# A change to a kernel

A Trainium2 kernel in raw Bass. Each change is traced through the code before it is run; then its result is given, and at the end why.

## The inputs

From the reference program:

~~~python
kernel_name = 'mk_prb_d1_jaxref_r4_fb2474'
_drawn_inputs = setup_inputs
def setup_inputs(seed: int=0):
    np.random.seed(seed)
    _w = jnp.asarray
    def _L0_attn_setup():
        import jax, jax.numpy as jnp
        import numpy as np
        B, S, E = (2, 512, 256)
        H, D = (16, 64)
        def _attention(q, k, v):
            dtype = q.dtype
            logits = jnp.einsum('bqhd,bkhd->bhqk', q.astype(jnp.float32), k.astype(jnp.float32))
            logits = logits / jnp.sqrt(jnp.float32(q.shape[-1]))
            mask = jnp.tril(jnp.ones((q.shape[1], q.shape[1]), dtype=jnp.bool_))
            neg = jnp.asarray(-0.7 * jnp.finfo(logits.dtype).max, dtype=logits.dtype)
            logits = jnp.where(mask, logits, neg)
            probs = jax.nn.softmax(logits, axis=-1).astype(dtype)
            return jnp.einsum('bhqk,bkhd->bqhd', probs, v)
        key = jax.random.key(seed)
        k1, k2, k3 = jax.random.split(key, 3)
        x = jax.random.normal(k1, (B, S, E), dtype=jnp.float32)
        w_qkv = jax.random.normal(k2, (E, H, 3 * D), dtype=jnp.float32) * 0.01
        w_out = jax.random.normal(k3, (H, D, E), dtype=jnp.float32) * 0.01
        return {'x': x, 'w_qkv': w_qkv, 'w_out': w_out}
    _L0_attn_in = _L0_attn_setup()
    def _L0_ffn_setup():
        import jax, jax.numpy as jnp
        import numpy as np
        E = 8
        K = 2
        CAP_FACTOR = 1.0
        key = jax.random.key(seed)
        k0, k1, k2, k3 = jax.random.split(key, 4)
        B, S, M, H = (4, 512, 256, 1024)
        x = jax.random.normal(k0, (B, S, M), jnp.float32)
        wg = jax.random.normal(k1, (M, E), jnp.float32) * 0.02
        w1 = jax.random.normal(k2, (E, M, H), jnp.float32) * 0.02
        b1 = jnp.zeros((E, H), jnp.float32)
        w2 = jax.random.normal(k3, (E, H, M), jnp.float32) * 0.02
        b2 = jnp.zeros((E, M), jnp.float32)
        return {'x': x, 'wg': wg, 'w1': w1, 'b1': b1, 'w2': w2, 'b2': b2}
    _L0_ffn_in = _L0_ffn_setup()
    _d = {'L0_attn_x': _L0_attn_in['x'], 'L0_attn_w_qkv': _L0_attn_in['w_qkv'], 'L0_attn_w_out': _L0_attn_in['w_out'], 'L0_ffn_wg': _L0_ffn_in['wg'], 'L0_ffn_w1': _L0_ffn_in['w1'], 'L0_ffn_b1': _L0_ffn_in['b1'], 'L0_ffn_w2': _L0_ffn_in['w2'], 'L0_ffn_b2': _L0_ffn_in['b2']}
    _x0 = _d['L0_attn_x']
    _d['L0_attn_x'] = jax.random.normal(jax.random.fold_in(jax.random.key(seed), 1), (8, 1024, 256), dtype=_x0.dtype)
    del _x0
    return _d
def setup_inputs(seed=0):
    import zlib
    import numpy as np
    out = dict(_drawn_inputs(seed))
    spreads = {'L0_ffn_b1': (0.0, 0.308), 'L0_ffn_b2': (0.0, 0.1)}
    factors = {'L0_attn_w_qkv': 8.0, 'L0_attn_w_out': 8.0}
    for name, (base, spread) in spreads.items():
        noise = np.random.default_rng([zlib.crc32(name.encode()), seed]).standard_normal(out[name].shape)
        drawn = base * np.exp(spread * noise) if base else spread * noise
        out[name] = jnp.asarray(drawn.astype(out[name].dtype))
    for name, factor in factors.items():
        out[name] = (out[name] * factor).astype(out[name].dtype)
    return out
~~~

## The kernel

This version passes the check below. Parts that the changes do not touch are left out, as marked.

~~~python
from contextlib import ExitStack
import numpy as np
import concourse.bass as bass
from concourse import mybir
F32, F32R, BF16 = mybir.dt.float32, mybir.dt.float32r, mybir.dt.bfloat16
U32 = mybir.dt.uint32
ALU, ACT, AX = mybir.AluOpType, mybir.ActivationFunctionType, mybir.AxisListType
P = 128
BATCH, SEQ, MODEL = 8, 1024, 256
TOKENS = BATCH * SEQ
TILES = TOKENS // P
MC = MODEL // P
HEADS, HDIM = 16, 64
PAIRS = HEADS // 2
QT = SEQ // P
# ... lines 16 to 22 left out
class Count:
    def __init__(self, sem, per, start=0):
        self.sem, self.per, self.start = sem, per, start
    def at(self, n, k):
        return n * self.per + (self.start + k)
# ... lines 28 to 47 left out
def layernorm_and_router(nc, k, x, wg, xn_dram, logits):
    UT = 4
    UNITS = TILES // UT
# ... lines 51 to 55 left out
    with ExitStack() as c:
        sb = lambda n, s, d=F32: c.enter_context(nc.sbuf_tensor(n, s, d))
        ps = lambda n, s: c.enter_context(nc.psum_tensor(n, s, F32))
        sem = lambda n: c.enter_context(nc.semaphore(n))
# ... lines 60 to 78 left out
        back, kept = Count(sem("s_gt"), 1), Count(sem("s_gtc"), 1)
# ... lines 80 to 102 left out
        def _(e):
# ... lines 104 to 116 left out
            def invert(n):
                ts = of_pair(n)
                e.wait_ge(rooted.sem, rooted.at(n, 1))
                e.reciprocal(guess[:], root[:, ts]).then_inc(refine.sem, 1)
# ... lines 121 to 123 left out
                e.scalar_tensor_tensor(sq[:], mv[:, ts, 1], EPS, sq[:], ALU.add, ALU.mult).then_inc(refine.sem, 1)
                e.wait_ge(refine.sem, refine.at(n, 3))
                e.tensor_scalar(sq[:], sq[:], -0.5, 1.5, ALU.mult, ALU.add).then_inc(refine.sem, 1)
# ... lines 127 to 145 left out
        def _(e):
# ... lines 147 to 158 left out
            def keep(u):
                e.wait_ge(back.sem, back.at(u, 1))
# ... lines 161 to 174 left out
        def _(e):
# ... lines 176 to 195 left out
            def turn(u):
# ... lines 197 to 199 left out
                e.transpose(pG[u % 2][:].rearrange("p t c -> p (t c)"), lT[u % 2][:], k["ident"][:]).then_inc(back.sem, 1)
# ... lines 201 to 210 left out
def route(nc, k, logits, pick, slot_token, prefetch, biases, round_first):
    E = EXPERTS
    SLOT_TILES = SLOTS // P
    with ExitStack() as c:
        sb = lambda n, s, d=F32: c.enter_context(nc.sbuf_tensor(n, s, d))
        sem = lambda n: c.enter_context(nc.semaphore(n))
# ... lines 217 to 228 left out
        GT = 2
        GROUPS, MARKS, RING = TILES // GT, GT * TOPK, 4
        column = sb("column", [P, MARKS, P])
        slot_low = sb("slot_low", [P, TILES, TOPK])
        slot_high = sb("slot_high", [P, TILES, TOPK])
# ... lines 234 to 236 left out
        pD, pN = (c.enter_context(nc.psum_tensor(n, [P, TOPK, E, TILES], F32)) for n in ("pD", "pN"))
# ... lines 238 to 251 left out
        def _(e):
            small = {"allow_small_or_imprecise_dtypes": True}
            e.iota(ramp[:], [[0, TILES], [-1, E]], base=E, channel_multiplier=0, **small).then_inc(s_iota, 1)
            e.iota(column[:], [[0, MARKS], [1, P]], base=0, channel_multiplier=0, **small)
            e.iota(token[:], [[P, TILES]], base=0, channel_multiplier=1, **small).then_inc(s_iota, 1)
            biases(e)
        @block.vector
        def _(e):
# ... lines 260 to 268 left out
            chain(e.tensor_reduce(tot[:], ex[:], AX.X, ALU.add))
            chain(e.reciprocal(mx[:], tot[:]))
            chain(e.tensor_tensor(score[:], ex[:], wide(mx[:]), ALU.mult))
            e.wait_ge(s_iota, 1)
            for j in range(TOPK):
# ... lines 274 to 278 left out
                if j == 0:
                    e.wait_ge(s_hot, 1)
                    chain(e.scalar_tensor_tensor(score[:], hot[:, j], -4.0, score[:], ALU.mult, ALU.add))
            chain(e.tensor_tensor(tot[:], top[:, 0, :], top[:, 1, :], ALU.add))
            chain(e.reciprocal(mx[:], tot[:]))
# ... lines 284 to 286 left out
            for j in range(TOPK):
                for x in range(E):
                    init = 0.0 if j == 0 else run[:, 0, x, TILES - 1:TILES]
                    ins = e.tensor_tensor_scan(run[:, j, x, :], pN[:, j, x, :], zeros[:], init, ALU.add, ALU.add)
                chain(ins)
            chain(e.tensor_tensor(rank[:], run[:], pD[:], ALU.add))
# ... lines 293 to 295 left out
            chain(e.tensor_reduce(pos[:], rank[:].rearrange("p j e t -> p j t e"), AX.X, ALU.add))
            chain(e.tensor_scalar(val[:], pos[:], float(CAP), None, ALU.is_lt))
            chain(e.tensor_tensor(pos[:], pos[:], val[:], ALU.mult))
            chain(e.scalar_tensor_tensor(col[:], down[:], -float(CAP), pos[:], ALU.mult, ALU.add))
            row = pick[:, :, 0:TOPK].rearrange("p t j -> p j t")
            chain(e.tensor_scalar(row, col[:], float(E * CAP), None, ALU.add))
# ... lines 302 to 306 left out
            chain(e.scalar_tensor_tensor(high[:], high[:], 1.0, val[:], ALU.add, ALU.mult))
            chain(e.tensor_scalar(slot_high[:].rearrange("p t j -> p j t"), high[:], 1.0, None, ALU.subtract))
            def marks(i, first):
                for b in range(RING):
# ... lines 311 to 314 left out
                    for slot, at, done_ in ((slot_high, at_high, high_), (slot_low, at_low, low_)):
                        e.tensor_tensor(at[b][:], column[:], slot[:, bass.ds(g * GT, GT), :].rearrange("p t (j o) -> p (t j) o", o=1).to_broadcast([P, MARKS, P]),
# ... lines 317 to 324 left out
        def _(e):
# ... lines 326 to 329 left out
            def puts(i, first):
                for b in range(RING):
# ... lines 332 to 337 left out
                    for t in range(GT):
                        ms = slice(t * TOPK, (t + 1) * TOPK)
                        ins = e.activation(put[b][:, ms, :], at_high[b][:, ms, :], ACT.Copy,
                                           scale=token[:, bass.ds(g * GT + t, 1)])
# ... lines 342 to 346 left out
        def _(e):
# ... lines 348 to 354 left out
            def add(i, first, last):
# ... lines 356 to 363 left out
            add(0, True, False)
            with e.Fori(1, GROUPS // RING - 1) as i:
                add(i, False, False)
            add(GROUPS // RING - 1, False, True)
def weight_loads(nc, ctx, w1, b1, w2):
    sb = lambda n, s, d=F32: ctx.enter_context(nc.sbuf_tensor(n, s, d))
    t = {"w1r": sb("w1r", [P, MC, HIDDEN]), "w2r": sb("w2r", [P, HC, MODEL]), "b1r": sb("b1r", [EXPERTS * HC, P]),
         "w1h0": sb("w1h0", [P, MC, HIDDEN], F32R), "w2h0": sb("w2h0", [P, HC, MODEL], F32R),
         "rows": ctx.enter_context(nc.sbuf_tensor("rows", [P, 1], U32)),
         **{n: ctx.enter_context(nc.semaphore(n)) for n in ("s_wload", "s_b1", "s_whi", "s_rows")}}
# ... lines 374 to 381 left out
    def biases(e):
        e.iota(t["rows"][:], [[0, 1]], base=0, channel_multiplier=1).then_inc(t["s_rows"], 1)
        e.wait_ge(t["s_rows"], 1)
        e.indirect_dma_start(t["b1r"][:], None, b1.rearrange("e (h p) -> (e h) p", p=P),
                             bass.IndirectOffsetOnAxis(ap=t["rows"][0:EXPERTS * HC, 0:1], axis=0)).then_inc(t["s_b1"], 16)
    return t, first, biases, round_first
class Start:
    TILES = QT + 1
    def __init__(self, nc, ctx, w_qkv, xn_dram):
        sb = lambda n, s, d=F32: ctx.enter_context(nc.sbuf_tensor(n, s, d))
        sem = lambda n: ctx.enter_context(nc.semaphore(n))
# ... lines 393 to 398 left out
        self.pr = [sb(f"pr{i}", [P, SEQ]) for i in range(-(-self.TILES // self.per))]
# ... lines 400 to 406 left out
        self.s_w, self.s_whi, self.s_wlo, self.s_late = (sem(f"s_start_{n}") for n in ("w", "whi", "wlo", "late"))
        self.s_xn = [sem(f"s_start_xn{i}") for i in range(len(self.pr))]
        self.s_yst = [sem(f"s_yst{i}") for i in range(4)]
    def load(self, e):
# ... lines 411 to 413 left out
        for i, room in enumerate(self.pr):
            n = min(self.per, self.TILES - self.per * i)
# ... lines 416 to 435 left out
def experts(nc, k, xn_dram, slot_token, raw, w1, w2, b2, y_dram, start_of_next):
# ... lines 437 to 439 left out
    GT = GS // P
    with ExitStack() as c:
        sb = lambda n, s, d=F32: c.enter_context(nc.sbuf_tensor(n, s, d))
        ps = lambda n, s: c.enter_context(nc.psum_tensor(n, s, F32))
        sem = lambda n: c.enter_context(nc.semaphore(n))
# ... lines 445 to 466 left out
        wlo = Count(sem("s_wlo"), 2)
# ... lines 468 to 491 left out
        def _(e):
            def load_w(x, q):
                e.dma_start(w1r[:], row(w1v, x).rearrange("e p c h -> (e p) c h")).then_inc(wload.sem, 16)
                e.dma_start(w2r[:], row(w2v, x).rearrange("e p c h -> (e p) c h")).then_inc(wload.sem, 16)
                e.dma_start(b2c[q][:], row(b2, x).to_broadcast([P, MODEL])).then_inc(wload.sem, 16)
            e.dma_start(b2c[0][:], b2[0:1].to_broadcast([P, MODEL])).then_inc(wload.sem, 16)
            def body(i, first, last):
                for par in range(2):
                    x = 2 * i + par
                    for g in range(PER):
                        sg, q = PER * x + g, g % 2
                        if g == 0 and not (last and par == 1):
                            e.wait_ge(wlo.sem, wlo.at(x, 2))
# ... lines 505 to 514 left out
                            load_w(x + 1, 1 - par)
                        if last and par == 1 and g == 1:
                            start_of_next.load(e)
                        for t in range(GT):
                            if first and par == 0 and g == 0:
                                continue
# ... lines 521 to 563 left out
        def _(e):
            def rows(sg, half, q, first=False):
# ... lines 566 to 573 left out
            def up(sg, par, q, hc, first):
# ... lines 575 to 579 left out
                ws = slice(hc * P, (hc + 1) * P)
# ... lines 581 to 587 left out
            def down(sg, par, q, t, first):
# ... lines 589 to 592 left out
                ts_ = slice(t * P, (t + 1) * P)
# ... lines 594 to 600 left out
            rows(0, 0, 0, True)
            e.wait_ge(s_b1c0, 1)
            def body(i, first, last):
                for par in range(2):
                    x = 2 * i + par
                    for g in range(PER):
                        sg = PER * x + g
                        start = first and par == 0 and g == 0
                        for hc in range(HC):
                            if g == 0 and hc == 0:
                                e.wait_ge(wlo.sem, wlo.at(x, 1))
                            up(sg, par, g % 2, hc, start)
                            if hc == 2 and not (last and par == 1 and g == PER - 1):
                                rows(sg + 1, i * PER + (par * PER + g + 1) // 2, (g + 1) % 2)
                            if g == 1 and hc == 1:
                                e.wait_ge(wlo.sem, wlo.at(x, 2))
# ... lines 617 to 623 left out
        def _(e):
            def rows(sg, q, first=False):
# ... lines 626 to 633 left out
            rows(0, 0, True)
            def body(i, first, last):
                for par in range(2):
# ... lines 637 to 640 left out
                    for g in range(PER):
                        sg, q = PER * x + g, g % 2
                        start = first and par == 0 and g == 0
                        for hc in range(HC):
# ... lines 645 to 652 left out
                            if hc == 2 and not (last and par == 1 and g == PER - 1):
                                rows(sg + 1, (g + 1) % 2, start)
            loop(e, body)
        @block.vector
        def _(e):
            def rows(sg, q):
# ... lines 659 to 662 left out
            def split(x, q, j):
                raw, hi, lo = ((w1r, w1h[q], w1l[q]), (w2r, w2h[q], w2l[q]))[j]
                e.wait_ge(whi.sem, whi.at(x, j + 1))
                e.tensor_tensor(lo[:], raw[:], hi[:].bitcast(F32), ALU.subtract).then_inc(wlo.sem, 1)
            def down(sg, par, t, first):
# ... lines 668 to 672 left out
                e.tensor_tensor(yb[t][:], pY[t % 2][:], b2c[par][:], ALU.add).then_inc(yv.sem, 1)
            split(0, 0, 0)
            split(0, 0, 1)
            rows(0, 0)
            def body(i, first, last):
                for par in range(2):
                    x = 2 * i + par
                    for g in range(PER):
                        sg, q = PER * x + g, g % 2
                        start = first and par == 0 and g == 0
                        for hc in range(HC):
# ... lines 684 to 686 left out
                            if hc == 2 and not (last and par == 1 and g == PER - 1):
                                rows(sg + 1, (g + 1) % 2)
# ... lines 689 to 695 left out
def attention_and_sum(nc, k, x, xn_dram, w_qkv, w_out, pick, y_dram, out, start):
    UNITS = BATCH * PAIRS
    HALF = 512
    HT = HALF // P
    GQ = 2 * P
    GROUPS = SEQ // GQ
    AHEAD = Start.TILES
    VW = 4 * HDIM
    BL = 32
    QUARTERS = P // BL
    ROUNDS = [(3, 2), (4, 1), (5, 0), (6,), (7,)]
# ... lines 707 to 712 stand in the diff
    OFFSET = {3: 0, 2: HALF, 4: 0, 1: HALF + 2 * P, 5: 0, 0: HALF + 2 * P, 6: 0, 7: 0}
    width = lambda i: (i + 1) * P
    multiplied_width = {0: 2 * P, 4: 6 * P}
    room = lambda n, i: (len(ROUNDS) * n + ROUND_OF[i]) % RING
    column = lambda n, i, h: 4 * room(n, i) + 2 * ROUNDS[ROUND_OF[i]].index(i) + h
# ... lines 718 to 742 stand in the diff
    def run_at(n, s):
        for j, (later, step) in enumerate(RUN_STEP):
# ... lines 745 to 759 stand in the diff
    class Pieces:
        def __init__(self, sem_, own):
            self.sem, self.value, at = sem_, {}, 0
            for n in range(-1, UNITS + 1):
                for _, p in pieces(n):
                    at += own(p)
                    self.value[n, p] = at
        def at(self, n, name):
            return self.value[n, name]
    with ExitStack() as c:
        sb = lambda n, s, d=F32: c.enter_context(nc.sbuf_tensor(n, s, d))
        ps = lambda n, s: c.enter_context(nc.psum_tensor(n, s, F32))
        sem = lambda n: c.enter_context(nc.semaphore(n))
        two = lambda f: [f(i) for i in range(2)]
        qh, ql = (sb(n, [P, SEQ], F32R) for n in ("qh", "ql"))
        kh, kl = ([two(lambda i: sb(f"{n}f{i}", [P, HALF], F32R)), [sb(f"{n}s", [P, HALF], F32R)] * 2] for n in ("kh", "kl"))
        vv = two(lambda i: sb(f"vv{i}", [P, QT, VW]))
        pT = [sb(f"pT{g}", [P, 2, 2 * g + 2, GQ]) for g in range(GROUPS)]
        sq = {g: sb(f"squares{g}", [P, QUARTERS, 4, 2 * g + 2, BL]) for g in (2, 3)}
        wide = {g: pT[g][:].rearrange("p h k q -> p (h k q)").rearrange("p (a x r) -> p a x r", x=4, a=QUARTERS) for g in (2, 3)}
        pr = start.pr + [sb(f"pr{i}", [P, SEQ]) for i in range(len(start.pr), 2 * RING)]
        negm, rsum, rinv = (sb(n, [P, 4 * RING]) for n in ("negm", "rsum", "rinv"))
        late = start.late
        oh, ol = (sb(f"o{n}", [P, 2 * GQ], F32R) for n in "hl")
        xnh, xnl = (sb(f"xn{n}", [P, 2 * QT, MC, P], F32R) for n in "hl")
# ... lines 785 to 787 left out
        res = sb("res", [P, QT, MODEL])
# ... lines 789 to 792 left out
        banks = [ps(f"W{i}", [P, HALF])[:] for i in range(3)]
        work_bank = lambda name: banks[BANK_OF.get(name, 0)]
# ... lines 795 to 804 left out
        with ExitStack() as pre:
# ... lines 806 to 808 left out
            raw_xn = [pr[t // CT][:, t % CT * MODEL:(t % CT + 1) * MODEL] for t in range(AHEAD)]
# ... lines 810 to 815 left out
            def _(e):
                for t in range(AHEAD):
# ... lines 818 to 824 left out
            def _(e):
                for t in range(AHEAD):
# ... lines 827 to 829 left out
            def _(e):
                for t in range(AHEAD):
                    e.wait_ge(s_hi, t + 1)
                    e.tensor_tensor(flat(xnl[:, t]), bank[t % 4][:, 0:MODEL], flat(xnh[:, t]).bitcast(F32),
                                    ALU.subtract).then_inc(s_lo, 1)
            @block.gpsimd
            def _(e):
# ... lines 837 to 846 stand in the diff
        act = Pieces(sem("s_act"), by_act)
        dve = Pieces(sem("s_dve"), by_dve)
        wload, wvload = Count(sem("s_wload_a"), 32), Count(sem("s_wvload"), 32)
        wscaled = Count(sem("s_wscaled"), 1)
        whi, wlo = (Count(sem(f"s_{n}_a"), MC) for n in ("whi", "wlo"))
# ... lines 852 to 857 left out
        summed = Count(sem("s_summed"), 1)
        block = c.enter_context(nc.Block())
        back = lambda n, s, d: (n, s - d) if s >= d else (n - 1, s - d + STEPS)
# ... lines 861 to 866 stand in the diff
        @block.sync
        def _(e):
            def load_w(m):
                for c_ in range(MC):
                    e.dma_start(wr[:, 2 * c_:2 * c_ + 2], wv[m % PAIRS][:, c_, :, 0:2 * HDIM]).then_inc(wload.sem, 16)
            def load_wv(m):
                for c_ in range(MC):
                    e.dma_start(wvr[:, c_], wvv[m % (PAIRS // 2)][:, c_, :, 2 * HDIM:]).then_inc(wvload.sem, 16)
            def place(n, g):
# ... lines 876 to 882 stand in the diff
                e.wait_ge(dve.sem, dve.at((b + 1) * PAIRS, f"o{g}"))
                e.dma_start(outv[:, b, 2 * g:2 * g + 2], res[:, 2 * g:2 * g + 2]).then_inc(stored[g].sem, 16)
            def refill(b, g):
                if b > 0:
                    e.wait_ge(stored[g].sem, stored[g].at(b - 1, 16))
                e.dma_start(res[:, 2 * g:2 * g + 2], xv[:, b, 2 * g:2 * g + 2]).then_inc(rload[g].sem, 16)
            load_w(1)
            load_wv(1)
            for n in range(UNITS):
                b, u = n // PAIRS, n % PAIRS
                if n + AHEAD < TILES:
                    if n > 0:
                        e.wait_ge(filled.sem, filled.at(n - 1, "xn"))
                    e.dma_start(xnt[:], xnv[n + AHEAD]).then_inc(xload.sem, 16)
                if n == 0:
# ... lines 898 to 916 stand in the diff
                    e.wait_ge(wvlo.sem, wvlo.at(n // 2, MC))
                    load_wv(n // 2 + 2)
                if b > 0 and u == 0:
                    store(b - 1, 3)
                    refill(b, 3)
            for g in range(GROUPS):
                store(BATCH - 1, g)
            for g in range(GROUPS):
                e.wait_ge(stored[g].sem, stored[g].at(BATCH - 1, 16))
        @block.tensor
# ... lines 927 to 935 stand in the diff
                    for ws, xs in ((wh, xnh), (wh, xnl), (wl, xnh)):
                        ins = e.matmul(W, ws[:, 2 * m + of_k], xs[:, t0:t0 + HT, m, :],
                                       start=(i == 0), stop=(i == 3 * MC - 1))
                        i += 1
                return ins
            def values_of(n, name):
# ... lines 942 to 945 left out
                t0 = (2 * pair // PAIRS) % 2 * QT + 2 * i
                for t in range(2):
                    terms = [(xs, ws, m) for m in range(MC) for xs, ws in ((xnh, wvh), (xnh, wvl), (xnl, wvh))]
                    for j, (xs, ws, m) in enumerate(terms):
                        ins = e.matmul(W[:, t * VW:(t + 1) * VW], xs[:, t0 + t, m, :], ws[:, m, :],
                                       start=(j == 0), stop=(j == len(terms) - 1))
                return ins
            def turn_xn(n):
                W = work_bank("xn")
# ... lines 955 to 958 left out
            def out_project(n, name):
                W, g, of = work_bank(name), int(name[1]), n - 1
                if of == 0 and g == 0:
                    e.wait_ge(s_wolo, 1)
                e.wait_ge(olo.sem, olo.at(of, RUN_OF[g] + 1))
                for t in range(2):
                    ts_ = slice(g % 2 * GQ + t * P, g % 2 * GQ + (t + 1) * P)
                    for i, (os_, ws) in enumerate(((oh, woh), (oh, wol), (ol, woh))):
                        ins = e.matmul(W[:, t * MODEL:(t + 1) * MODEL], os_[:, ts_], ws[:, of % PAIRS, :],
                                       start=(i == 0), stop=(i == 2))
                return ins
# ... lines 970 to 976 stand in the diff
                        ins = e.transpose(W[:, at * P:(at + 1) * P], room_of(unit, i, h)[:, cols], k["ident"][:])
                        at += 1
                return ins
            def work(n, name):
                same = [(m, p) for m in (n - 1, n) if m >= -1 for _, p in pieces(m) if BANK_OF.get(p, 0) == BANK_OF[name]]
                same = same[:same.index((n, name))]
                if same:
                    m, p = same[-1]
                    if by_act(p):
                        e.wait_ge(act.sem, act.at(m, p))
                    if by_dve(p):
                        e.wait_ge(dve.sem, dve.at(m, p))
                if name[0] == "p":
                    ins = project(n, name)
                elif name[0] == "v":
                    ins = values_of(n, name)
                elif name == "xn":
                    ins = turn_xn(n)
                elif name[0] == "t":
                    ins = turn_p(n, name)
                else:
                    ins = out_project(n, name)
# ... lines 999 to 1007 stand in the diff
                for i in ROUNDS[r]:
                    off, w = OFFSET[i], multiplied_width.get(i, width(i))
                    for f in range(-(-w // HALF)):
                        cols = min(HALF, w - f * HALF)
                        for j, (t, u) in enumerate(terms):
                            for h in range(2):
                                hs = slice(h * HDIM, (h + 1) * HDIM)
                                ins = e.matmul(S[h][:, off + f * HALF:off + f * HALF + cols], t[hs, i * P:(i + 1) * P],
                                               u[f][n % 2][hs, 0:cols], start=(j == 0), stop=(j == len(terms) - 1))
                                if (f + 1) * HALF >= w and j == len(terms) - 1:
                                    ins.then_inc(score.sem, 1)
            def values(n, j):
                groups = RUN_GROUPS[j]
# ... lines 1021 to 1027 stand in the diff
                            e.wait_ge(act.sem, act.at(m, name))
                        else:
                            e.wait_ge(dve.sem, dve.at(m, name))
                if j == 0:
                    e.wait_ge(act.sem, act.at(n // 2 * 2 - 1, "v1"))
                    if n > 0:
                        e.wait_ge(olo.sem, olo.at(n - 1, RUNS))
                else:
                    e.wait_ge(act.sem, act.at(n // 2 * 2, "v1"))
                    e.wait_ge(olo.sem, olo.at(n, j))
                for g in groups:
                    KT, o0 = 2 * g + 2, g % 2 * GQ
                    for kt in range(KT):
                        a = P if kt == KT - 1 else 0
                        for h in range(2):
                            hs = slice(h * HDIM, (h + 1) * HDIM)
                            vs = slice(n % 2 * P + h * HDIM, n % 2 * P + (h + 1) * HDIM)
                            turned_p = wide_of(g, h, kt, a // P) if in_squares(n, 2 * g) else pT[g][:, h, kt, a:GQ]
                            ins = e.matmul(O[hs, o0 + a:o0 + GQ], vv[n // 2 % 2][:, kt, vs], turned_p,
                                           start=(kt == 0), stop=(kt == KT - 1))
                ins.then_inc(pv.sem, 1)
            for _, name in pieces(-1):
                work(-1, name)
            for n, s in ALL + END:
                if n < UNITS and s % SUB == 0:
                    scores(n, s // SUB)
                for name in names_at(n, s):
                    work(n, name)
                if run_at(n, s):
                    values(*run_at(n, s))
        def keep(e, n, name):
            at = 0
            for i, h, k0, blocks in TURNS[name]:
# ... lines 1061 to 1066 left out
        def _(e):
            def softmax(n, j):
                i, h = ORDER[j]
                c0, p = column(n, i, h), room_of(n, i, h)[:, OFFSET[i]:OFFSET[i] + width(i)]
                e.wait_ge(negmax.sem, negmax.at(n, j + 1))
                e.activation(p, p, ACT.Exp, bias=negm[:, c0:c0 + 1], scale=-1.0, accum_out=rsum[:, c0:c0 + 1]).then_inc(expd.sem, 1)
            def work(n, name):
                W = work_bank(name)
                e.wait_ge(filled.sem, filled.at(n, name))
                if name == "xn":
                    ins = e.activation(xnh[:, (n + AHEAD) % (2 * QT)].rearrange("p m c -> p (m c)"), W[:, 0:MODEL], ACT.Copy)
                elif name[0] == "v":
                    i, pair = int(name[1]) + 2 * ((n + 1) % 2), (n + 1) // 2
                    if pair >= 2:
                        e.wait_ge(pv.sem, pv.at(2 * pair - 3, RUNS))
                    ins = e.activation(flat(vv[pair % 2][:, 2 * i:2 * i + 2, :]), W, ACT.Copy)
                elif name[0] == "t":
                    unit, g = min(n, UNITS - 1), TURNS[name][0][0] // 2
                    if unit > 0:
                        e.wait_ge(pv.sem, pv.at(unit - 1, RUN_OF[g] + 1))
# ... lines 1087 to 1093 stand in the diff
                e.wait_ge(pv.sem, pv.at(n, j + 1))
                if j == 0 and n > 0:
                    e.wait_ge(filled.sem, filled.at(n, "o3"))
                if j > 0:
                    e.wait_ge(filled.sem, filled.at(n + 1, f"o{j - 1}"))
                cols = slice(0, 2 * GQ) if j == 0 else slice((j - 1) * GQ, j * GQ)
                e.activation(oh[:, cols], O[:, cols], ACT.Copy).then_inc(ohi.sem, 1)
            for _, name in pieces(-1):
                work(-1, name)
# ... lines 1103 to 1111 stand in the diff
        @block.vector
        def _(e):
            def row_min(n, j):
                i, h = ORDER[j]
                r, off, w, c0 = ROUND_OF[i], OFFSET[i], width(i), column(n, i, h)
                if i == ROUNDS[r][0]:
                    m, q = (n, r - RING) if r >= RING else (n - 1, r - RING + len(ROUNDS))
                    if m >= 0:
                        for of in ROUNDS[q]:
                            if in_squares(m, of):
# ... lines 1122 to 1136 stand in the diff
                    e.wait_ge(act.sem, act.at(n, name))
                else:
                    e.wait_ge(filled.sem, filled.at(n, name))
                if name == "xn":
                    slot = (n + AHEAD) % (2 * QT)
                    ins = e.tensor_tensor(xnl[:, slot].rearrange("p m c -> p (m c)"), W[:, 0:MODEL],
                                          xnh[:, slot].rearrange("p m c -> p (m c)").bitcast(F32), ALU.subtract)
                elif name[0] == "o":
                    g, of = int(name[1]), n - 1
                    if of % PAIRS == 0:
                        e.wait_ge(rload[g].sem, rload[g].at(of // PAIRS, 16))
                    if of % QT // 2 == g:
                        e.wait_ge(summed.sem, summed.at(of, 1))
                    r = flat(res[:, 2 * g:2 * g + 2, :])
                    ins = e.tensor_tensor(r, W, r, ALU.add)
                elif name[0] == "t":
                    e.wait_ge(pv.sem, pv.at(UNITS - 2, RUN_OF[TURNS[name][0][0] // 2] + 1))
# ... lines 1154 to 1160 stand in the diff
            def square(n, i, h):
# ... lines 1162 to 1169 stand in the diff
            def run(n, j):
                cols = slice(0, 2 * GQ) if j == 0 else slice((j - 1) * GQ, j * GQ)
                e.wait_ge(ohi.sem, ohi.at(n, j + 1))
                e.tensor_tensor(ol[:, cols], O[:, cols], oh[:, cols].bitcast(F32), ALU.subtract).then_inc(olo.sem, 1)
            for _, name in pieces(-1):
                if by_dve(name):
# ... lines 1176 to 1209 stand in the diff
                for c_ in range(MC):
                    e.tensor_tensor(wl_[c_], wr_[c_], wh_[c_].bitcast(F32), ALU.subtract).then_inc(wlo.sem, 1)
            def split_wv(m):
                e.wait_ge(wvload.sem, wvload.at(m, 32))
                e.wait_ge(filled.sem, filled.at(2 * m, "v1"))
                for c_ in range(MC):
                    e.tensor_scalar(wvh[:, c_], flat(wvr[:, c_]), 1.0, 1.0, ALU.mult, ALU.mult).then_inc(wvhi.sem, 1)
# ... lines 1217 to 1229 stand in the diff
                e.tensor_copy(sel[:], pick[:, m, :]).then_inc(picked.sem, 1)
            def fetch(m, j):
                e.wait_ge(picked.sem, picked.at(m, 1))
                if m == 0 and j == 0:
# ... lines 1234 to 1237 left out
            def weigh(m):
# ... lines 1239 to 1242 left out
            def add(m):
                e.wait_ge(sum1.sem, sum1.at(m, 1))
                e.tensor_tensor(yg[0][:], yg[0][:], yg[1][:], ALU.add).then_inc(sum2.sem, 1)
            def total(m):
                e.wait_ge(sum2.sem, sum2.at(m, 1))
                g = m % QT // 2
                if m % QT == 0:
                    e.wait_ge(rload[g].sem, rload[g].at(m // QT, 16))
                else:
                    e.wait_ge(dve.sem, dve.at(m, f"o{g}"))
                r = res[:, m % QT, :]
# ... lines 1254 to 1268 stand in the diff
                    elif name == "split_w" and n + 1 < UNITS:
# ... lines 1270 to 1287 stand in the diff
    with ExitStack() as c:
        k = constants(nc, c)
        pick = c.enter_context(nc.sbuf_tensor("pick", [P, TILES, 4], U32))
        start = Start(nc, c, w_qkv, xn_dram)
        with ExitStack() as c1:
            slot_token = c1.enter_context(nc.sbuf_tensor("slot_token", [P, SLOTS // P], U32))
            raw, first_weights, biases, round_first = weight_loads(nc, c1, w1, b1, w2)
            with ExitStack() as c2:
                logits = c2.enter_context(nc.sbuf_tensor("logits", [P, TILES, EXPERTS], F32))
# ... lines 1297 to 1314 left out
~~~

## The check

Each version is built for the chip and then run in the instruction-level simulator with its race detector on. The run must end, and the outputs must be finite and agree with the reference within bounds. A version can fail by a data race, a semaphore race, a deadlock, NaN or inf, wrong values, a read of memory that it has not written, or a refusal by the build. The simulator fills memory that was never written with NaN and refuses most reads of bytes that still belong to an earlier tile.

## Change 1, to the kernel above

~~~diff
--- before.py
+++ after.py
@@ -707,6 +707,7 @@
     SUB, RING = 4, 3
     STEPS = SUB * len(ROUNDS)
     ORDER = [(i, h) for rows in ROUNDS for i in rows for h in range(2)]
+    SCALE_ORDER = [(i, h) for rows in ROUNDS for i in (rows if 0 not in rows else rows[::-1]) for h in range(2)]
     PLACE = {row: j for j, row in enumerate(ORDER)}
     FIRST = [sum(2 * len(rows) for rows in ROUNDS[:r]) for r in range(len(ROUNDS) + 1)]
     ROUND_OF = {i: r for r, rows in enumerate(ROUNDS) for i in rows}
@@ -718,25 +719,29 @@
     SQUARED = [4, 5, 6, 7]
     in_squares = lambda n, i: i in SQUARED and n < UNITS - 1
     TURNS = {"t30": [(3, 0, 0, 4)], "t31": [(3, 1, 0, 4)], "t20": [(2, 0, 0, 3)], "t21": [(2, 1, 0, 3)],
-             "t10": [(1, 0, 0, 2), (0, 0, 0, 1)], "t11": [(1, 1, 0, 2), (0, 1, 0, 1)]}
+             "t1": [(1, 0, 0, 2), (1, 1, 0, 2)], "t0": [(0, 0, 0, 1), (0, 1, 0, 1)]}
     TURNS |= {f"t{i}{h}{c}": [(i, h, c * HT, min(HT, i + 1 - c * HT))] for i in SQUARED for c in range(-(-(i + 1) // HT)) for h in range(2)}
-    STEP_OF = {"p2": 0, "p3": 1, "o0": 2,
-               "o1": 4, "v0": 5,
-               "t30": 8, "t31": 8, "o2": 9, "t20": 10, "t21": 10,
-               "v1": 12, "p0": 13, "t10": 14, "t11": 14,
-               "p1": 16, "o3": 17, "xn": 18}
-    BANK_OF = {"p2": 0, "p3": 1, "o0": 2,
-               "o1": 0, "v0": 1,
-               "t30": 2, "t31": 0, "o2": 1, "t20": 2, "t21": 0,
-               "v1": 1, "p0": 2, "t10": 0, "t11": 1,
-               "p1": 0, "o3": 2, "xn": 1}
+    STEP_OF = {"v0": 0, "xn": 1,
+               "t30": 4, "t31": 4, "o0": 5,
+               "t20": 8, "t21": 8, "o1": 9, "v1": 9, "p1": 10, "o2": 11,
+               "p0": 12, "t1": 13,
+               "t0": 16, "p2": 16, "p3": 17, "o3": 18}
+    ACT_STEP = {"v0": 2, "xn": 2, "t30": 4, "t31": 4, "t20": 8, "t21": 8, "v1": 10, "p1": 12,
+                "p0": 12, "t1": 13, "t0": 16, "p2": 17, "p3": 18}
+    DVE_STEP = {"xn": 3, "o0": 6, "o1": 10, "p1": 12, "o2": 12, "p0": 15, "p2": 19, "p3": 19, "o3": STEPS + 2}
+    BANK_OF = {"v0": 0, "xn": 1,
+               "t30": 2, "t31": 0, "o0": 1,
+               "t20": 2, "t21": 0, "o1": 1, "v1": 2, "p1": 0, "o2": 1,
+               "p0": 2, "t1": 0,
+               "t0": 2, "p2": 0, "p3": 1, "o3": 2}
     END_STEP = {4: (UNITS - 1, 12), 5: (UNITS - 1, 16), 6: (UNITS, 0), 7: (UNITS, 4)}
+    DVE_STEP |= {f"t6{h}{c}": 2 for h in range(2) for c in range(2)}
     END_TURNS = {at: [t for t in TURNS if int(t[1]) == i and len(t) == 4] for i, at in END_STEP.items()}
     BANK_OF |= {t: j % 3 for turns in END_TURNS.values() for j, t in enumerate(turns)}
-    BEFORE = ["p0", "p1", "v0", "v1"]
+    BEFORE = ["p0", "p1", "p2", "p3", "v0", "v1"]
     by_act = lambda name: name[0] in "pvx" or (name[0] == "t" and not (len(name) == 4 and name[2] == "1"))
     by_dve = lambda name: name[0] in "pox" or not by_act(name)
-    RUN_STEP = [(0, 19), (1, 7), (1, 15)]
+    RUN_STEP = [(1, 3), (1, 7), (1, 15)]
     RUN_GROUPS = [(0, 1), (2,), (3,)]
     RUN_OF = {g: j for j, groups in enumerate(RUN_GROUPS) for g in groups}
     RUNS = len(RUN_GROUPS)
@@ -745,15 +750,13 @@
             if s == step and 0 <= n - later < UNITS:
                 return n - later, j
         return None
-    POOL_AT = {"choose": 1, "place3_0": 4, "place3_1": 5, "split_w": 6, "fetch0": 8, "fetch1": 9, "weigh": 11, "add": 12,
-               "split_wv": 14, "place2_0": 16, "place2_1": 17, "total": 19}
+    POOL_AT = {"split_w": 1, "total": 5, "choose": 6, "fetch0": 8, "fetch1": 9, "weigh": 13, "add": 14, "split_wv": 17}
     turns_of = lambda i: [t for t in TURNS if i in [at[0] for at in TURNS[t]]]
     turn_unit = lambda n, t: n if t in STEP_OF else END_STEP[TURNS[t][0][0]][0]
     def pieces(n):
         if n < 0:
             return [(0, p) for p in BEFORE]
-        there = {"p0": n + 1 < UNITS, "p1": n + 1 < UNITS, "p2": n < UNITS, "p3": n < UNITS, "v0": n + 1 < UNITS,
-                 "v1": n + 1 < UNITS, "xn": n + AHEAD < TILES}
+        there = {p: n + 1 < UNITS for p in ("p0", "p1", "p2", "p3", "v0", "v1")} | {"xn": n + AHEAD < TILES}
         own = [(s, p) for p, s in STEP_OF.items() if there.get(p, n > 0 if p[0] == "o" else n < UNITS)]
         own += [(s, t) for (m, s), turns in END_TURNS.items() if m == n for t in turns]
         return sorted(own, key=lambda at: at[0])
@@ -837,10 +840,9 @@
                 for g in (2, 3):
                     e.memset(sq[g][:, :, 0::2, 2 * g + 1, :], 0.0)
         score, negmax, expd, scaled = (Count(sem(f"s_{n}"), len(ORDER)) for n in ("score", "negmax", "expd", "scaled"))
-        recip = Count(sem("s_recip"), QT)
+        recip = Count(sem("s_recip"), len(ROUNDS))
         squared = Count(sem("s_squared"), 2 * len(SQUARED))
-        placed = {g: Count(sem(f"s_placed{g}"), 16 * QUARTERS * (QUARTERS - 1)) for g in (2, 3)}
-        pool_placed = {g: Count(sem(f"s_pool_placed{g}"), 16 * QUARTERS) for g in (2, 3)}
+        placed = {g: Count(sem(f"s_placed{g}"), 16 * QUARTERS * QUARTERS) for g in (2, 3)}
         pv = Count(sem("s_pv"), RUNS)
         ohi, olo = Count(sem("s_ohi"), RUNS), Count(sem("s_olo"), RUNS)
         filled = Pieces(sem("s_filled"), lambda name: True)
@@ -861,6 +863,8 @@
         ALL = [(n, s) for n in range(UNITS) for s in range(STEPS)]
         END = [(UNITS, s) for s in range(STEPS)]
         names_at = lambda n, s: [p for at, p in pieces(n) if at == s] if n >= 0 else []
+        def read_at(n, s, step):
+            return [(m, p) for m in (n - 1, n) if m >= 0 for at, p in pieces(m) if step.get(p, at + 1) == s + (n - m) * STEPS]
         def strip(g, a, b):
             to, of = slice(b * BL, (b + 1) * BL), slice(a * BL, (a + 1) * BL)
             return wide[g][to, a].rearrange("p x r -> p (x r)"), sq[g][of, b].rearrange("p x k i -> p (x k i)")
@@ -876,7 +880,7 @@
                 e.wait_ge(squared.sem, squared.at(n, 4 * g - 4))
                 if n > 0:
                     e.wait_ge(pv.sem, pv.at(n - 1, RUN_OF[g] + 1))
-                for a in range(QUARTERS - 1):
+                for a in range(QUARTERS):
                     for b in range(QUARTERS):
                         e.dma_start(*strip(g, a, b)).then_inc(placed[g].sem, 16)
             def store(b, g):
@@ -898,19 +902,16 @@
                     e.wait_ge(s_wolo, 1)
                     for g in range(GROUPS):
                         refill(0, g)
+                if n + 2 < UNITS:
+                    e.wait_ge(wlo.sem, wlo.at(n, MC))
+                    load_w(n + 2)
                 if n > 0:
                     place(n - 1, 3)
                 if b > 0 and u == 0:
-                    store(b - 1, 0)
-                    store(b - 1, 1)
-                    refill(b, 0)
-                    refill(b, 1)
-                if n + 2 < UNITS:
-                    e.wait_ge(wlo.sem, wlo.at(n, MC))
-                    load_w(n + 2)
-                if b > 0 and u == 0:
-                    store(b - 1, 2)
-                    refill(b, 2)
+                    for g in range(3):
+                        store(b - 1, g)
+                    for g in range(3):
+                        refill(b, g)
                 if n < UNITS - 1:
                     place(n, 2)
                 if n % 2 == 0 and n // 2 + 2 < UNITS // 2:
@@ -927,9 +928,9 @@
         def _(e):
             def project(n, name):
                 W, f, of_k = work_bank(name), int(name[1]) // 2, int(name[1]) % 2
-                unit = n + (f == 0)
+                unit = n + 1
                 t0 = unit // PAIRS % 2 * QT + f * HT
-                if name == "p0" and n >= 0:
+                if name == "p1" and n >= 0:
                     e.wait_ge(wlo.sem, wlo.at(n, MC))
                 i = 0
                 for m in range(MC):
@@ -970,7 +971,7 @@
             def turn_p(n, name):
                 W, unit, at = work_bank(name), min(n, UNITS - 1), 0
                 i, h, _, _ = TURNS[name][-1]
-                e.wait_ge(scaled.sem, scaled.at(unit, PLACE[i, h] + 1))
+                e.wait_ge(scaled.sem, scaled.at(unit, SCALE_ORDER.index((i, h)) + 1))
                 for i, h, k0, blocks in TURNS[name]:
                     for b in range(blocks):
                         cols = slice(OFFSET[i] + (k0 + b) * P, OFFSET[i] + (k0 + b + 1) * P)
@@ -999,9 +1000,11 @@
                 ins.then_inc(filled.sem, 1)
             def scores(n, r):
                 if r == 0:
-                    e.wait_ge(dve.sem, dve.at(n - 1, "p1"))
+                    e.wait_ge(dve.sem, dve.at(n - 1, "p0"))
+                    if n == 0:
+                        e.wait_ge(dve.sem, dve.at(n - 1, "p1"))
                 if r == 1:
-                    e.wait_ge(dve.sem, dve.at(n, "p3"))
+                    e.wait_ge(dve.sem, dve.at(n - 1, "p3"))
                 if (n, r) > (0, 0):
                     e.wait_ge(negmax.sem, negmax.at(n, FIRST[r]))
                 terms = [(qh, kh), (qh, kl), (ql, kh)]
@@ -1021,7 +1024,6 @@
                 if in_squares(n, 2 * groups[0]):
                     g = groups[0]
                     e.wait_ge(placed[g].sem, placed[g].at(n + 1, 0))
-                    e.wait_ge(pool_placed[g].sem, pool_placed[g].at(n + 1, 0))
                 else:
                     for m, name in [(turn_unit(n, t), t) for g in groups for i in (2 * g, 2 * g + 1) for t in turns_of(i)]:
                         if by_act(name):
@@ -1087,7 +1089,7 @@
                     ins = keep(e, n, name)
                 else:
                     f, of_k = int(name[1]) // 2, int(name[1]) % 2
-                    unit = n + (f == 0)
+                    unit = n + 1
                     ins = e.activation(kh[f][unit % 2][:] if of_k else qh[:, f * HALF:(f + 1) * HALF], W, ACT.Copy)
                 ins.then_inc(act.sem, 1)
             def run(n, j):
@@ -1103,9 +1105,9 @@
             for n, s in ALL + END:
                 if run_at(*back(n, s, 1)):
                     run(*run_at(*back(n, s, 1)))
-                for name in names_at(*back(n, s, 1)):
+                for m, name in read_at(n, s, ACT_STEP):
                     if by_act(name):
-                        work(back(n, s, 1)[0], name)
+                        work(m, name)
                 r, x = s // SUB, s % SUB
                 if n < UNITS and FIRST[r] + x < FIRST[r + 1]:
                     softmax(n, FIRST[r] + x)
@@ -1122,15 +1124,15 @@
                                 e.wait_ge(squared.sem, squared.at(m, 2 * SQUARED.index(of) + h + 1))
                             else:
                                 for t in turns_of(of):
-                                    if TURNS[t][0][1] == h:
+                                    if h in [at[1] for at in TURNS[t]]:
                                         e.wait_ge(filled.sem, filled.at(turn_unit(m, t), t))
                 e.wait_ge(score.sem, score.at(n, FIRST[r + 1] - 1 + h))
                 e.tensor_tensor_reduce(room_of(n, i, h)[:, off:off + w], S[h][:, off:off + w], late[:, SEQ - w:], 1.0, -MASKED,
                                        ALU.add, ALU.min, negm[:, c0:c0 + 1]).then_inc(negmax.sem, 1)
-            def reciprocals(n, i):
-                c0 = column(n, i, 0)
-                e.wait_ge(expd.sem, expd.at(n, PLACE[i, 1] + 1))
-                e.reciprocal(rinv[:, c0:c0 + 2], rsum[:, c0:c0 + 2]).then_inc(recip.sem, 1)
+            def reciprocals(n, r):
+                c0, c1 = column(n, ROUNDS[r][0], 0), column(n, ROUNDS[r][-1], 1) + 1
+                e.wait_ge(expd.sem, expd.at(n, FIRST[r + 1]))
+                e.reciprocal(rinv[:, c0:c1], rsum[:, c0:c1]).then_inc(recip.sem, 1)
             def work(n, name):
                 W = work_bank(name)
                 if by_act(name):
@@ -1154,7 +1156,7 @@
                     ins = keep(e, n, name)
                 else:
                     f, of_k = int(name[1]) // 2, int(name[1]) % 2
-                    unit, cols = n + (f == 0), slice(f * HALF, (f + 1) * HALF)
+                    unit, cols = n + 1, slice(f * HALF, (f + 1) * HALF)
                     hi, lo = (kh[f][unit % 2][:], kl[f][unit % 2][:]) if of_k else (qh[:, cols], ql[:, cols])
                     ins = e.tensor_tensor(lo, W, hi.bitcast(F32), ALU.subtract)
                 ins.then_inc(dve.sem, 1)
@@ -1162,8 +1164,7 @@
                 g, KT = i // 2, i + 1
                 if n > 0 and i % 2 == 0 and h == 0:
                     e.wait_ge(placed[g].sem, placed[g].at(n, 0))
-                    e.wait_ge(pool_placed[g].sem, pool_placed[g].at(n, 0))
-                e.wait_ge(scaled.sem, scaled.at(n, PLACE[i, h] + 1))
+                e.wait_ge(scaled.sem, scaled.at(n, SCALE_ORDER.index((i, h)) + 1))
                 e.transpose(sq[g][:, :, 2 * h + i % 2, 0:KT, :],
                             room_of(n, i, h)[:, OFFSET[i]:OFFSET[i] + KT * P].rearrange("p (k b i) -> p b k i", b=QUARTERS, i=BL)
                             ).then_inc(squared.sem, 1)
@@ -1176,34 +1177,35 @@
                     work(-1, name)
             for n, s in ALL + END:
                 r, x = s // SUB, s % SUB
+                m, q = back(n, s, SUB)[0], (r - 1) % len(ROUNDS)
+                if x == 0 and 0 <= m < UNITS:
+                    reciprocals(m, q)
                 if run_at(*back(n, s, 1)):
                     run(*run_at(*back(n, s, 1)))
+                for of, name in read_at(n, s, DVE_STEP):
+                    if by_dve(name):
+                        work(of, name)
                 if n < UNITS and x < len(ROUNDS[r]):
                     for h in range(2):
                         row_min(n, FIRST[r] + 2 * x + h)
                 if (n, s) == (0, 2):
                     e.wait_ge(s_wohi, 1)
                     e.tensor_tensor(wol[:], wo_raw, woh[:].bitcast(F32), ALU.subtract).then_inc(s_wolo, 1)
-                if n < UNITS and 2 <= x < 2 + len(ROUNDS[r]):
-                    reciprocals(n, ROUNDS[r][x - 2])
-                for name in names_at(*back(n, s, 1)):
-                    if by_dve(name):
-                        work(back(n, s, 1)[0], name)
-                m, q = back(n, s, SUB)[0], (r - 1) % len(ROUNDS)
-                if x >= 2 and 0 <= m < UNITS and in_squares(m, ROUNDS[q][0]):
-                    square(m, ROUNDS[q][0], x - 2)
+                if x == 2 and 0 <= m < UNITS and in_squares(m, ROUNDS[q][0]):
+                    for h in range(2):
+                        square(m, ROUNDS[q][0], h)
         @block.gpsimd
         def _(e):
             def scale(n, j):
-                i, h = ORDER[j]
+                i, h = SCALE_ORDER[j]
                 c0, p = column(n, i, h), room_of(n, i, h)[:, OFFSET[i]:OFFSET[i] + width(i)]
-                e.wait_ge(recip.sem, recip.at(n, j // 2 + 1))
+                e.wait_ge(recip.sem, recip.at(n, ROUND_OF[i] + 1))
                 e.tensor_scalar(p, p, rinv[:, c0:c0 + 1], 1.0, ALU.mult, ALU.mult).then_inc(scaled.sem, 1)
             def split_w(m):
                 e.wait_ge(wload.sem, wload.at(m, 32))
                 e.tensor_scalar(raw_q, raw_q, -QSCALE, 1.0, ALU.mult, ALU.mult).then_inc(wscaled.sem, 1)
                 e.wait_ge(wscaled.sem, wscaled.at(m, 1))
-                e.wait_ge(filled.sem, filled.at(m, "p3"))
+                e.wait_ge(filled.sem, filled.at(m - 1, "p3"))
                 for c_ in range(MC):
                     e.tensor_scalar(wh_[c_], wr_[c_], 1.0, 1.0, ALU.mult, ALU.mult).then_inc(whi.sem, 1)
                 e.wait_ge(whi.sem, whi.at(m, MC))
@@ -1217,13 +1219,6 @@
                 e.wait_ge(wvhi.sem, wvhi.at(m, MC))
                 for c_ in range(MC):
                     e.tensor_tensor(wvl[:, c_], flat(wvr[:, c_]), wvh[:, c_].bitcast(F32), ALU.subtract).then_inc(wvlo.sem, 1)
-            def place_rest(n, g, b):
-                if b == 0:
-                    e.wait_ge(squared.sem, squared.at(n, 4 * g - 4))
-                    if n > 0:
-                        e.wait_ge(pv.sem, pv.at(n - 1, RUN_OF[g] + 1))
-                for i in (b, b + 1):
-                    e.dma_start(*strip(g, QUARTERS - 1, i)).then_inc(pool_placed[g].sem, 16)
             def choose(m):
                 if m > 0:
                     e.wait_ge(summed.sem, summed.at(m - 1, 1))
@@ -1254,15 +1249,18 @@
                 e.tensor_tensor(r, r, yg[0][:], ALU.add).then_inc(summed.sem, 1)
             e.wait_ge(s_wo, 16)
             e.tensor_scalar(woh[:], wo_raw, 1.0, 1.0, ALU.mult, ALU.mult).then_inc(s_wohi, 1)
-            for n, s in ALL:
+            for n, s in ALL + END:
                 r, x = s // SUB, s % SUB
                 m, q = back(n, s, SUB)[0], (r - 1) % len(ROUNDS)
-                if x >= 2:
-                    scale(n, FIRST[r] + x - 2)
-                elif m >= 0 and len(ROUNDS[q]) > 1:
-                    scale(m, FIRST[q] + 2 + x)
+                if x == 0 and 0 <= m < UNITS:
+                    for j in range(FIRST[q], FIRST[q + 1]):
+                        scale(m, j)
                 for name, at in POOL_AT.items():
                     if s != at:
+                        continue
+                    if name == "total" and n > 0:
+                        total(n - 1)
+                    if n == UNITS:
                         continue
                     if name == "choose":
                         choose(n)
@@ -1270,18 +1268,12 @@
                         split_w(n)
                     elif name == "split_wv" and n % 2 == 0 and n // 2 + 1 < UNITS // 2:
                         split_wv(n // 2)
-                    elif name[:6] == "place3" and n > 0:
-                        place_rest(n - 1, 3, 2 * int(name[7]))
-                    elif name[:6] == "place2" and n < UNITS - 1:
-                        place_rest(n, 2, 2 * int(name[7]))
                     elif name[:5] == "fetch":
                         fetch(n, int(name[5]))
                     elif name == "weigh":
                         weigh(n)
                     elif name == "add":
                         add(n)
-                    elif name == "total":
-                        total(n)
 def program(nc, x, w_qkv, w_out, wg, w1, b1, w2, b2, out):
     xn_dram = nc.dram_tensor("xn", (TOKENS, MODEL), F32).ap()
     y_dram = nc.dram_tensor("y", (SLOTS, MODEL), F32).ap()
~~~

### Trace

1. Hunks in diff order.
 - `SCALE_ORDER` added: round 2 is reversed.
 - Turns regrouped as `t1`/`t0`. New `STEP_OF` and `BANK_OF`, new `ACT_STEP` and `DVE_STEP`. `BEFORE` gains p2/p3. `RUN_STEP` and `POOL_AT` move.
 - `recip` counts 5 per unit. `placed` counts all 16 DMAs, and `pool_placed` is gone.
 - `read_at` replaces `names_at(*back(...))` on the ACT and DVE queues.
 - Sync: `place` does all four `a`; loads and stores are reordered.
 - PE: `project` uses unit n+1. Waits move to p1, `SCALE_ORDER`, `(n-1,"p0")` and `(n-1,"p3")`.
 - DVE: reciprocals per round, both squares at x == 2. Pool: whole-round `scale` at x == 0, `total(n-1)` at step 5, loop over `ALL + END`.

2. Score order. ROUNDS give FIRST = [0,4,8,12,14,16] and STEPS = 20. `SCALE_ORDER` entries 8..11 are (0,0),(0,1),(5,0),(5,1). Pool scales in that order, and PE and DVE both wait through `SCALE_ORDER.index`. `t1` uses the last entry (1,1), index 7, so it waits for 8, which covers row 1. `t0` waits for 10, covering row 0. The order is consistent.

3. Reciprocals. For round 0 the columns are 4*room .. 4*room+3, contiguous. For rounds 3 and 4, c1-c0 = 2. The wait `expd.at(n, FIRST[r + 1])` covers every row of the round; Pool waits for `ROUND_OF[i] + 1`. Could `rinv` be overwritten while Pool still scales? Room reuse passes through `row_min`, which waits for `squared` or `filled`, and those wait for `scaled`. `expd` for the new round follows `negmax`, so that is ordered.

4. Semaphore order on ACT. `Pieces` counts in `pieces(n)` order, so the queue must emit in that order. The ACT pieces are v0, xn, t30, t31, t20, t21, v1, p1, p0, t1, t0, p2, p3. Their `ACT_STEP` values are 2,2,4,4,8,8,10,12,12,13,16,17,18, nondecreasing. In unit 63 the t4 turns default to 13, before t1 at 13 in list order, and t5 to 17. The order agrees.

5. Same for DVE: xn 3, o0 6, o1 10, p1 12, o2 12, p0 15, p2 19, p3 19, o3 22. In unit 63, t41x is 13, t51x is 17, o3 is 22. Value 22 means step 2 of the next unit: `step.get(p, at + 1) == s + (n - m) * STEPS` with n-m = 1, s = 2. There the m = n-1 piece comes first, then xn at step 3. Unit 64's t6 turns have step 2 and also follow o3 of unit 63. The order agrees.

6. Q/K overwrites. p0 rewrites `qh[:, 0:512]` for n+1. Its last readers are rows 0..3, the last in `scores(n, 2)` at step 8; PE issues p0 at 12. p2 and p3 rewrite the upper qh and the single-buffered `kh[1]`; the last reader is `scores(n, 4)` at step 16, issued before p2 at 16. ACT waits for `filled`, and by the Trainium skill's TensorE page matmuls complete in program order. `kh[0]` alternates on `unit % 2`. Readers: `scores(n,0)` waits for `dve.at(n - 1, "p0")`, which follows p1 in count; unit 0 has p0 before p1 in `BEFORE`, hence the extra p1 wait. `scores(n,1)` waits for p3. Closed.

7. Weights. `split_w(n)` at Pool step 1 waits for `filled.at(m - 1, "p3")`, the last reader of the old weights. p1 at step 10 is now the first user, and carries the `wlo` wait. `load_w(n + 2)` waits for `wlo.at(n, MC)`.

8. Banks. Bank 0 runs v0, t31, t21, p1, t1, p2; bank 1: xn, o0, o1, o2, p3; bank 2: t30, t20, v1, p0, t0, o3. `work` waits for the previous occupant's ACT and DVE readers. PE t30 of unit n+1 at step 4 needs o3 of n from DVE at (n+1,2), which depends on nothing later. PE t1 at 13 needs p1 on ACT 12 and DVE 12, both reachable. No cycle here.

9. O and oh. `values(n,0)` at (n+1,3) waits for `olo.at(n - 1, RUNS)`, produced on DVE at (n,16). `run(n,0)` waits for `filled.at(n, "o3")`, PE (n,18). o2 at PE step 11 needs run 1, DVE step 8; o3 at 18 needs run 2, DVE step 16. In order.

10. Placement. `placed` totals 16*16 per unit and g. `place(n,2)` waits for squares 4 and 5 (DVE steps 10 and 14), and its consumer is PE (n+1,7). `place(n-1,3)` waits for square 7 at (n,2), consumer PE (n,15). Removing `pool_placed` takes its DMAs and waits together. At n = 8b+1, PE xn needs a load queued behind `store(b-1,3)`, which needs DVE o3 at (8b+1,2). DVE reaches it with only `scores(n,0)` from the new unit, already issued. No hang.

11. Sum. `total(63)` runs at (64,5), since Pool now covers END. It waits for `dve.at(63, "o3")`, emitted at (64,2). So far sound.

12. The last unit itself. `pieces(64)` has the t6 turns at 0, the t7 turns at 4, and o0..o3, because `there.get(p, n > 0 if p[0] == "o" ...)` is true for o at 64. PE uses `names_at(64, 18)`, so it issues o3 and increments `filled`. Which trip of the DVE loop reads it? Its step is `"o3": STEPS + 2` = 22. At n = 64, m = 64 the test is 22 == s, but `END = [(UNITS, s) for s in range(STEPS)]` stops at s = 19. With m = 64 and n = 65 it would match s = 2, and no trip (65, 2) exists. In the version before, `names_at(*back(n, s, 1))` took unit 64's o3 (step 17) at (64,18).

13. Is another call present? The DVE loop ends with the two `square` calls, and the next line is `@block.gpsimd`. The prologue calls only `work(-1, name)`. So `work(64, "o3")` is never issued on DVE.

14. Consequence. `Pieces` builds `value` over `range(-1, UNITS + 1)`, so `dve.at(64, "o3")` counts that missing increment. It is the last DVE piece, so the semaphore stops exactly one short. Sync ends with `store(g)` for BATCH-1; for g = 3, `e.wait_ge(dve.sem, dve.at((b + 1) * PAIRS, f"o{g}"))` is on unit 64's o3. It is never met, and the final `stored[3]` wait is behind it. For g = 0..2 the steps 6, 10, 12 are reached.

15. Remaining places. Unit 64's t7 turns are read by default at step 5; t6 on DVE at 2. The bank waits for them (t601 on bank 2 after o3 of 63) are met. xn slots: piece n = 7 writes tile 16 into slot 0, while the projections there already read batch 1 and the last batch-0 values came at n = 6. No overlap found.

16. Weighing. No data race or wrong operand was found ahead of the end. The certain fault, on every schedule, is the unread last o3: sync waits for an increment that nobody makes. Forecast: the kernel hangs at the final store of group 3, seen either by the build or by the simulator.

Verdict before the run: it deadlocks (chance of passing: 3 in 100).

### Result

The version deadlocked.

~~~text
DeadlockException: Deadlock detected!
simulate(): machine quiescent with 5 timeline(s) still parked — deadlock:
  The program has branches, so an instruction said to be still to come may never run.
  Core 0: SP is stuck at I-12337 (DMACopy, kernel.py:888): s_dve (Sem198) is 574 and must be >= 575. Everything found on this core that adds to it has run; DVE I-40523 (TensorTensor, kernel.py:1153) is the last in program order.
  Core 0: ACT is stuck at I-44523 (EventSemaphore, just after kernel.py:1102): barrier_Pool_Activation_PE_DVE_SP_release (Sem97) is 0 and must be >= 1. PL I-44532 (EventSemaphore) would add 4, but comes 1 instruction after I-44531, where PL is stuck.
  Core 0: PE is stuck at I-44525 (EventSemaphore, just after kernel.py:968): barrier_Pool_Activation_PE_DVE_SP_release (Sem97) is 0 and must be >= 1. PL I-44532 (EventSemaphore) would add 4, but comes 1 instruction after I-44531, where PL is stuck.
  Core 0: DVE is stuck at I-44527 (EventSemaphore, just after kernel.py:1174): barrier_Pool_Activation_PE_DVE_SP_release (Sem97) is 0 and must be >= 1. PL I-44532 (EventSemaphore) would add 4, but comes 1 instruction after I-44531, where PL is stuck.
  Core 0: PL is stuck at I-44531 (EventSemaphore, just after kernel.py:1249): barrier_Pool_Activation_PE_DVE_SP_gather (Sem96) is 3 and must be >= 4. SP I-44528 (Drain) would add 1, but comes 4 instructions after I-12337, where SP is stuck.
~~~

## Trying a fix

Steps 12 to 14 found this: SP stands at s_dve 574, needing 575, because the `"o3": STEPS + 2` entry leaves unit 64's o3 unread. A repair must issue that work last on DVE; one call after the loop does, while earlier units keep their step.

~~~diff
--- before.py
+++ after.py
@@ -1195,4 +1195,5 @@
                     for h in range(2):
                         square(m, ROUNDS[q][0], h)
+            work(UNITS, "o3")
         @block.gpsimd
         def _(e):
~~~

The added call is the last DVE piece in `Pieces` order, so it supplies count 575. Its own waits are met: PE fills unit 64's o3 at step 18, and `total(63)` raises `summed` at (64,5) after unit 63's o3. No other piece has a step of 20 or more. The remaining risk is a race or a wrong value that the hang hid, in the moved turns, projections or residual sums; none was found in the printed lines. Chance of passing: 88 in 100.

The patched version passed the check.

The run confirms the single added DVE call: the check passes and shows no second fault; the patched version was not run on a chip. It cures the fault, since the missing add and its increment are really issued. It adds no order beyond what o3 needs, as the loop has no later DVE work, and gives up no part of the change. The highest `ACT_STEP` value is 18, so that queue needs no such call.

## Why change 1 failed

The rule is from the code: a wait whose increment is never issued cannot end. `Pieces` counts a piece whether or not a queue issues it. Before the change a piece was read one step after its fill, so unit 64's o3, the latest piece there, was still inside END. A chip would hang too, as the Trainium skill's page on debugging hangs lists unsatisfiable semaphore waits.

The trace in hindsight. The forecast before the first run was right, and by the true cause. Steps 12 to 14 decided it and hold. Step 16 left open "either by the build or by the simulator"; the simulator reported it. The patched version passes with the rest of the schedule unchanged, so the check found no other fault there; a pass does not by itself prove each argument of the other steps. The deciding steps rested on no left-out line; the wait of PE's xn for its load, which step 10 uses, is in the left-out body of `turn_xn`, so that point was inferred.

To carry over. When a consumer's step is moved past the end of its unit in a software-pipelined loop, check for each queue that the drain trips still reach the last unit's piece, and compare the issued increments with the count the final wait expects.
